# A change to a kernel

A Trainium2 kernel in raw Bass. Each change is traced through the code before it is run; then its result is given, and at the end why.

## The inputs

The reference program's inputs, by name, type and shape:

~~~text
x: float32 [12500, 64]
src: int32 [212500]
dst: int32 [212500]
edge_attr_64: float32 [212500, 64]
edge_weight: float32 [212500]
L0_gnn_Wf1: float32 [64, 64]
L0_gnn_bf1: float32 [64]
L0_gnn_Wf2: float32 [64, 64]
L0_gnn_bf2: float32 [64]
L0_gnn_Wl: float32 [64, 64]
L0_gnn_bl: float32 [64]
L0_gnn_gamma: float32 [64]
L0_gnn_beta: float32 [64]
L1_gnn_W1: float32 [64, 64]
L1_gnn_b1: float32 [64]
L1_gnn_W2: float32 [64, 64]
L1_gnn_b2: float32 [64]
~~~

## The kernel

This version passes the check below. Parts that the changes do not touch are left out, as marked.

~~~python
from contextlib import ExitStack
import concourse.bass as bass
from concourse import mybir
F32 = mybir.dt.float32
BF16 = mybir.dt.bfloat16
I32 = mybir.dt.int32
ALU = mybir.AluOpType
ACT = mybir.ActivationFunctionType
AX = mybir.AxisListType
P = 128
D = 64
T = 8
S = 4
TQ = 4
ROWS_Q = TQ * P
PARTS = 3
SHARE = 2
LOADS = 4
W = D + 1
FAR = float(1 << 20)
# ... lines 21 to 26 stand in the diff
LEVELS = 7
SW = 3 * D + 2
TAIL = 64
def sizes(n_nodes, n_edges):
    blocks = -(-n_nodes // P)
    blocks_padded = -(-blocks // T) * T
    groups = -(-n_edges // (P * T))
# ... lines 34 to 37 left out
def program(nc, n_nodes, n_edges, x, src, dst, dst_next, ew, rbf, w, out, wxh_rows, x1_rows, sorted_rows, q_block_row,
            seed_rows, rel_rows, region_rows, run_rows, key_rows, part_rows):
    NB, NBP, NG, NQ = sizes(n_nodes, n_edges)
# ... lines 41 to 50 left out
    with ctx:
        def sb(name, shape, dt=F32):
            return ctx.enter_context(nc.sbuf_tensor(name, shape, dt))
# ... lines 54 to 110 left out
        hi_s, lo_s, hi_d, lo_d, far = (
# ... lines 112 to 123 left out
        node_iota = sb("node_iota", [P, 2])
# ... lines 125 to 131 left out
        node_1, block_row, extra_row, flag_f, low, high, bad = (scalars[:, k:k + 1] for k in range(7))
# ... lines 133 to 139 left out
        row_i = sb("row_i", [P, 2], I32)
        row_f = sb("row_f", [P, 2])
        onehot = [sb(f"onehot{u}", [P, T, NB], BF16) for u in range(2)]
        masked = sb("masked", [P, T, NB])
        run = sb("run", [P, NB])
        base = sb("base", [P, NB])
        cnt = [sb(f"cnt{k}", [P, NB]) for k in range(3)]
# ... lines 147 to 153 stand in the diff
        in_t = sb("in_t", [P, T * D])
        hid_t = sb("hid_t", [P, T * D])
        f_s = sb("f_s", [P, T, D])
        iota_i = f_s.rearrange("p t d -> p (t d)")[:, 0:2 * P].bitcast(I32)
        rest = sb("rest", [P, T * D])
        q_rows = [tmp_space[:, u * 4 * TQ * W:(u + 1) * 4 * TQ * W].rearrange("p (q t w) -> p q t w", q=4, t=TQ)
                  for u in range(LOADS)]
# ... lines 161 to 182 left out
        FZ = (CAP - KEEP) // P * RW // 2
        fill_zeros = spaces[0][:, 2 * NT + NC * P // 2:2 * NT + NC * P // 2 + FZ]
        next_i = spaces[0][:, 2 * NT + NC * P // 2 + FZ:3 * NT + NC * P // 2 + FZ].bitcast(I32)
# ... lines 186 to 190 left out
        def count_of(i, j, back=0):
            return i * S + (S + 1 + j - back)
        def seed(e, *sems, n=S):
            for s in sems:
                e.sem_inc(s, n)
        def stepper(e, s, n=0):
            n = [n]
            def step(ins):
                ins.then_inc(s, 1)
                n[0] += 1
                e.wait_ge(s, n[0])
# ... lines 202 to 211 left out
        def counting(layer, hi):
# ... lines 213 to 223 left out
            def vector(e):
# ... lines 225 to 247 left out
                step(e.tensor_tensor(pair.rearrange("p (b t) -> p b t", t=T),
                                     ps_cnt[0:M, 0:8 * T].rearrange("p (b t) -> p b t", t=T),
                                     at_block[:, None, :].broadcast_to([M, 8, T]), ALU.mult))
                step(e.tensor_reduce(at_block, pair.rearrange("p (b t) -> p b t", t=T), AX.X, ALU.add))
                step(e.tensor_scalar(block_of, iota[0:M, 0:NA], row_f[0:M, 1:2], None, ALU.is_equal))
                step(e.tensor_tensor(spread.rearrange("p (a b) -> p a b", b=8),
                                     block_of.unsqueeze(2).broadcast_to([M, NA, 8]),
                                     at_block[:, None, :].broadcast_to([M, NA, 8]), ALU.mult))
                e.wait_ge(c_tot, 2)
                step(e.tensor_copy(cnt[0][:, :], ps_rank[:, 0:NB]))
                step(e.tensor_scalar(cnt[0][:, :], cnt[0][:, :], float(ROWS_Q - 1), None, ALU.add))
# ... lines 259 to 276 left out
                step(e.tensor_scalar(run[:, :], b[:, :], float(ROWS_Q), None, ALU.mult))
            n_spread = 6 + 4 + 5
            n_steps = n_spread + 6 + 2 * (NB - 1).bit_length() + 5
            def tensor(e):
                seed(e, *c_mm, n=1)
# ... lines 282 to 305 left out
        w_t, w_ev, w_f, w_b, w_add, w_hi, w_r1, w_mid, w_lo = (
            first(f"wxh_{k}") for k in ("t", "ev", "f", "b", "add", "hi", "r1", "mid", "lo"))
# ... lines 308 to 316 left out
        def set_up():
# ... lines 318 to 320 left out
            with nc.Block() as block:
                @block.gpsimd
                def _(e):
# ... lines 324 to 335 left out
                    e.affine_select(out=tri[:, :], in_=ones[:, :], compare_op=ALU.is_gt, fill=0.0,
                                    base=0, pattern=[[1, P]], channel_multiplier=-1).then_inc(s_const, 1)
                    e.affine_select(out=before8[:, :, :], in_=before8[:, :, :], compare_op=ALU.is_gt, fill=0.0,
                                    base=0, pattern=[[1, T], [-1, T]], channel_multiplier=0).then_inc(s_const, 1)
                    e.wait_ge(w_add, GN)
                    e.dma_start(wxh_rows.rearrange("(b p) d -> p b d", p=P), wxh_f).then_inc(w_out, 16)
                    e.wait_ge(w_out, 16)
                @block.sync
                def _(e):
                    for t, a in ((src_i, src), (dst_i, dst), (next_i, dst_next), (ew_s, ew)):
# ... lines 346 to 355 stand in the diff
                        e.wait_ge(w_lo, g + 1)
                        e.dma_start(part_rows[g * T * P:(g + 1) * T * P, :].rearrange("(b p) w -> p b w", p=P),
                                    wxh[:, g * T:(g + 1) * T, :, :].rearrange("p b c d -> p b (c d)")).then_inc(w_parts, 16)
                    e.wait_ge(s_fill, 48)
                    e.wait_ge(w_parts, 16 * GN)
                @block.scalar
                def _(e):
# ... lines 363 to 412 left out
                def _(e):
# ... lines 414 to 418 left out
                    step(e.tensor_copy(node_iota[:, :], node_iota_i[:, :]))
                    e.wait_ge(s_in, 64)
                    for a, hi, lo in ((src_i, hi_s, lo_s), (dst_i, hi_d, lo_d)):
# ... lines 422 to 425 left out
                    step(e.tensor_scalar(far[:, :], hi_s[:, :], float(NB), FAR, ALU.is_ge, ALU.mult))
# ... lines 427 to 429 left out
                    step(e.tensor_scalar(below, dst_f, float(NB * P), None, ALU.is_lt))
                    step(e.tensor_tensor(below, below, dst_f, ALU.mult))
                    step(e.tensor_reduce(ends[1][:, 0:NG], grouped(below), AX.X, ALU.max))
                    n = 0
                    for k, op in enumerate((ALU.min, ALU.max)):
                        for c in range(NGC):
# ... lines 436 to 438 left out
                            step(e.tensor_scalar(diag[:, :], ident[:, :], col[:, 0:1], None, ALU.mult))
# ... lines 440 to 443 left out
                    step(e.tensor_scalar(diag[:, :], ident[:, :], bad, None, ALU.mult))
# ... lines 445 to 450 left out
                    step(e.tensor_reduce(low, ps_h[:, P:2 * P], AX.X, ALU.max))
                    step(e.scalar_tensor_tensor(out=sorted_i[:, :], in0=low, scalar=0.5, in1=flag_f,
                                                op0=ALU.is_lt, op1=ALU.mult))
                    step(e.tensor_scalar(first, first, float((NB - 1) * P), None, ALU.min))
# ... lines 455 to 476 left out
                    step(e.scalar_tensor_tensor(out=moved, in0=hi_s, scalar=1.0, in1=below, op0=ALU.add, op1=ALU.mult))
                    last_blocks = grouped(hi_d[:, :])[:, :, T - 1:T]
                    step(e.tensor_copy(octet_blocks[:, :, 0:1], first_blocks))
                    step(e.scalar_tensor_tensor(out=octet_blocks[:, :, 1:2], in0=last_blocks, scalar=1.0,
                                                in1=grouped(below)[:, :, T - 1:T], op0=ALU.add, op1=ALU.mult))
                    step(e.tensor_scalar(octet_blocks[:, :, 1:2], octet_blocks[:, :, 1:2], -1.0, None, ALU.add))
                    step(e.tensor_copy(block_iota[:, :, :], iota[:, 0:NB].unsqueeze(2).broadcast_to([P, NB, T])))
                    step(e.tensor_tensor(not_tri[:, :], ones[:, :], tri[:, :], ALU.subtract))
                    step(e.tensor_copy(iota_rep[:, :, :], iota[:, 1:P + 1].unsqueeze(2).broadcast_to([P, P, RUN])))
                    step(e.tensor_scalar(node_1, node_iota[:, 0:1], 1.0, None, ALU.add))
# ... lines 487 to 493 stand in the diff
            in_, d_, x_, u_ = (shared_sem(f"reload_{k}") for k in ("in", "d", "x", "u"))
            word = tmp_space[:, 0:NT].bitcast(I32)
            gate = only_if(flag_of(layer), False)
            with nc.Block() as block:
                @block.sync
                @gate
# ... lines 500 to 508 left out
                def _(e):
                    step = stepper(e, d_)
                    e.wait_ge(in_, 48)
                    for a, hi, lo in ((src_i, hi_s, lo_s), (dst_i, hi_d, lo_d)):
# ... lines 513 to 516 left out
                    step(e.tensor_scalar(far[:, :], hi_s[:, :], float(NB), FAR, ALU.is_ge, ALU.mult))
# ... lines 518 to 529 left out
        def messages(layer, hi, lo, idx, table):
# ... lines 531 to 533 left out
            xg, sc = ([sem(f"m{layer}_{k}_{j}") for j in range(S)] for k in ("xg", "sc"))
            ld = [shared_sem(f"m_ld_{j}") for j in range(S)]
            pad = shared_sem("m_pad")
            gi, m, lo_w, oh, rk, bs, rn, ww, pr, pr2, c1, c2, c3, po, tr, ev, h1, si, f2, f1 = (
                shared_sem(f"m_{k}") for k in (
                    "gi", "m", "lo", "oh", "rk", "bs", "rn", "ww", "pr", "pr2", "c1", "c2", "c3", "po",
                    "tr", "ev", "h1", "si", "f2", "f1"))
            gate = only_if(flag_of(layer), False)
            passes = NG // S
            tiles = lambda i, j: bass.ds(i * (S * T) + j * T, T)
            def sync(e):
                r = rbf.rearrange("(g p t) k -> g p (t k)", p=P, t=T)
                with e.Fori(0, passes) as i:
                    for j in range(S):
                        e.wait_ge(tr, count_of(i, j, S))
                        e.dma_start(rbf_s[j], r[bass.ds(i * S + j, 1), :, :].rearrange("g p n -> (g p) n")
                                    ).then_inc(ld[j], 16)
            def scalar(e):
                with e.Fori(0, passes) as i:
                    for j in range(S):
                        if layer == 0:
                            e.wait_ge(h1, count_of(i, j, 1))
                            e.wait_ge(tr, count_of(i, j))
                            e.copy(in_t[:, :], ps_t[:, :]).then_inc(ev, 1)
                        e.wait_ge(sc[j], i * (16 * T) + 16 * T)
                        e.copy(rows[j][:, :, D], lo[:, tiles(i, j)]).then_inc(lo_w, 1)
                        if layer == 0:
                            e.wait_ge(f2, count_of(i, j, 1))
                            e.wait_ge(h1, count_of(i, j))
                            e.activation(hid_t[:, :], ps_h[:, :], ACT.Silu, bias=wts["bf1"][:, 0:1]).then_inc(si, 1)
                if layer == 0:
                    e.copy(agg[:, :, :], xs[:, :, :])
            def tensor(e):
                with e.Fori(0, passes) as i:
                    for j in range(S):
                        if layer == 0:
                            e.wait_ge(ld[j], i * 16 + 16)
                            e.wait_ge(ev, count_of(i, j, 1))
# ... lines 572 to 574 left out
                            last.then_inc(tr, 1)
                        e.wait_ge(rn, count_of(i, j, 1))
                        e.wait_ge(oh, count_of(i, j))
# ... lines 578 to 583 left out
                        last.then_inc(rk, 1)
                        if layer:
                            continue
                        e.wait_ge(si, count_of(i, j, 1))
                        e.wait_ge(ev, count_of(i, j))
                        e.matmul(ps_h[:, :], wts["wf1"][:, :], in_t[:, :], start=True, stop=True).then_inc(h1, 1)
                        e.wait_ge(f1, count_of(i, j, 1))
                        e.wait_ge(si, count_of(i, j))
# ... lines 592 to 594 left out
                        last.then_inc(f2, 1)
            def vector(e):
                with e.Fori(0, passes) as i:
                    for j in range(S):
                        at = tiles(i, j)
                        e.wait_ge(m, count_of(i, j, S))
                        e.tensor_copy(gidx[j][:, :], idx[:, at]).then_inc(gi, 1)
                        e.wait_ge(rk, count_of(i, j, 2))
                        e.wait_ge(ww, count_of(i, j, 2))
                        e.tensor_tensor(onehot[j % 2][:, :, :], hi[:, at].unsqueeze(2).broadcast_to([P, T, NB]),
                                        iota[:, None, 0:NB].broadcast_to([P, T, NB]), ALU.is_equal).then_inc(oh, 1)
                        e.wait_ge(c3, count_of(i, j, 1))
                        e.tensor_tensor(same[:, :, :], hi[:, at].unsqueeze(2).broadcast_to([P, T, T]),
                                        hi[:, at].unsqueeze(1).broadcast_to([P, T, T]), ALU.is_equal).then_inc(c1, 1)
                        e.wait_ge(c1, count_of(i, j))
                        e.tensor_tensor(same[:, :, :], same[:, :, :], before8[:, :, :], ALU.mult).then_inc(c2, 1)
                        e.wait_ge(po, count_of(i, j, 1))
                        e.wait_ge(c2, count_of(i, j))
                        e.tensor_reduce(same8[:, :], same[:, :, :], AX.X, ALU.add).then_inc(c3, 1)
                        e.wait_ge(ww, count_of(i, j, 1))
                        e.wait_ge(rn, count_of(i, j, 1))
                        e.wait_ge(rk, count_of(i, j))
                        e.tensor_tensor(base[:, :], run[:, :], ps_rank[:, 0:NB], ALU.add).then_inc(bs, 1)
                        e.wait_ge(bs, count_of(i, j))
                        e.tensor_tensor(run[:, :], run[:, :], ps_cnt[:, 0:NB], ALU.add).then_inc(rn, 1)
                        e.wait_ge(pr, count_of(i, j, 1))
                        e.tensor_tensor(masked[:, :, :], onehot[j % 2][:, :, :],
                                        base[:, None, :].broadcast_to([P, T, NB]), ALU.mult).then_inc(ww, 1)
                        e.wait_ge(c3, count_of(i, j))
                        e.wait_ge(ww, count_of(i, j))
                        e.tensor_reduce(rank8[:, :], masked[:, :, :], AX.X, ALU.add).then_inc(pr, 1)
                        e.wait_ge(pr, count_of(i, j))
                        e.tensor_tensor(rank8[:, :], rank8[:, :], same8[:, :], ALU.add).then_inc(pr2, 1)
                        e.wait_ge(sc[j], i * (16 * T) + 16 * T)
                        e.wait_ge(pr2, count_of(i, j))
                        e.tensor_tensor(pos[j][:, :], rank8[:, :], far[:, at], ALU.add).then_inc(po, 1)
                        if layer == 0:
                            e.wait_ge(m, count_of(i, j, 1))
                            e.wait_ge(f2, count_of(i, j))
# ... lines 634 to 639 left out
                        e.tensor_tensor(rows[j][:, :, 0:D], rows_in, other, ALU.mult).then_inc(m, 1)
            def gpsimd(e):
# ... lines 642 to 644 left out
                for j in range(S):
                    e.dma_start(seed_rows[j:j + 1, :], zeros[0:1, 0:16]).then_inc(sc[j], 16 * T)
                for j in range(S):
                    e.wait_ge(sc[j], 16 * T)
                def gather(j, i):
# ... lines 650 to 652 left out
                    for t in range(T):
                        e.indirect_dma_start(
                            out=gathered[j][:, t, :], out_offset=None, in_=table,
                            in_offset=bass.IndirectOffsetOnAxis(ap=gidx[j][:, t:t + 1], axis=0),
                            bounds_check=n_nodes - 1, oob_is_err=False).then_inc(xg[j], 16)
                def scatter(j, i):
                    e.wait_ge(m, count_of(i, j))
                    e.wait_ge(lo_w, count_of(i, j))
                    e.wait_ge(po, count_of(i, j))
                    e.sem_inc(s_go, 1)
                    for t in range(T):
                        e.indirect_dma_start(
                            out=sorted_rows, out_offset=bass.IndirectOffsetOnAxis(ap=pos[j][:, t:t + 1], axis=0),
                            in_=rows[j][:, t, :], in_offset=None,
                            bounds_check=NQ * ROWS_Q - 1, oob_is_err=False).then_inc(sc[j], 16)
# ... lines 668 to 677 left out
                for j in range(S):
                    e.wait_ge(sc[j], 16 * T * (passes + 1))
                for j in range(S):
                    e.wait_ge(xg[j], 16 * T * passes)
            with nc.Block() as block:
                def part(seeds, body):
                    def run_(e):
                        seed(e, *seeds)
# ... lines 686 to 689 left out
                block.scalar(part((ev, si, lo_w), scalar))
                block.tensor(part((rk, tr, h1, f2), tensor))
                block.vector(part((gi, oh, c1, c2, c3, bs, rn, ww, pr, pr2, po, f1, m), vector))
# ... lines 693 to 695 left out
        def sorted_messages():
            own = stage_sems(0)
            found = carve(0, (S, T * RW // 2), (S, T * D), (S, PARTS * D // 2))
            rows_f = [a.rearrange("p (t w) -> p t w", t=T) for a in found[0:S]]
            rows_b = [a.bitcast(BF16).rearrange("p (t w) -> p t w", t=T) for a in found[0:S]]
            rbf_s = found[S:2 * S]
            near = [a.bitcast(BF16) for a in found[2 * S:3 * S]]
            counts = ps_rank[:, 0:NB * TQ]
            base_ps = ps_rank[:, NB * TQ:NB * (TQ + 1)]
            filters_t, product = f_s[:, :, :].rearrange("p t d -> p (t d)"), rest[:, :]
            window_half = lambda j, h: window_t[:, j % 2, :].rearrange("p (q h n) -> p h q n", h=2, n=P)[:, h, :, :]
            msg, left = (a[:, 0:T * D].rearrange("p (t d) -> p t d", d=D) for a in (ps_cnt, ps_agg[1]))
# ... lines 708 to 717 stand in the diff
            gate = only_if(sorted_i, True)
            def after(body, i, j, by=1):
                body(i + (j + by) // S, (j + by) % S)
            with nc.Block() as block:
                @block.sync
                @cleared(1)
                @gate
                def _(e):
                    r = rbf.rearrange("(g p t) k -> g p (t k)", p=P, t=T)
                    q = rel_rows[0:NT, :].rearrange("(g t) p -> g (t p)", t=T)
                    with e.Fori(0, passes) as i:
                        for j in range(S):
                            e.wait_ge(tr, count_of(i, j, S))
                            e.dma_start(rbf_s[j], r[bass.ds(i * S + j, 1), :, :].rearrange("g p n -> (g p) n")
                                        ).then_inc(ld[j], 16)
                            e.wait_ge(wi, count_of(i, j, 2))
# ... lines 734 to 736 left out
                            e.wait_ge(xw, count_of(i, j, S))
# ... lines 738 to 744 left out
                def _(e):
                    seed(e, ev, si, fe, hw, mw)
                    def inputs(i, j):
                        e.wait_ge(h1, count_of(i, j, 1))
                        e.wait_ge(tr, count_of(i, j))
                        e.copy(in_t[:, :], ps_t[:, :]).then_inc(ev, 1)
                    def hidden(i, j):
                        e.wait_ge(f2, count_of(i, j, 1))
                        e.wait_ge(h1, count_of(i, j))
                        e.activation(hid_t[:, :], ps_h[:, :], ACT.Silu, bias=wts["bf1"][:, 0:1]).then_inc(si, 1)
                    def filters(i, j):
                        e.wait_ge(m, count_of(i, j, 1))
                        e.wait_ge(f2, count_of(i, j))
                        e.activation(filters_t, ps_f[:, :], ACT.Identity, bias=wts["bf2_col"][:, 0:1]).then_inc(fe, 1)
                    def high_part(i, j):
                        e.wait_ge(sc[j], i * (16 * T) + 16 * T)
                        e.wait_ge(bk, count_of(i, j))
                        e.copy(rows_b[j][:, :, 0:D], msg).then_inc(hw, 1)
                    def middle_part(i, j):
                        e.wait_ge(r1, count_of(i, j))
                        e.copy(rows_b[j][:, :, D:2 * D], left).then_inc(mw, 1)
# ... lines 766 to 789 left out
                def _(e):
                    seed(e, rk, tr, h1, f2, xw, bk)
                    empty = block_iota[:, :, :].rearrange("p n t -> p (n t)")[:, 0:PAIRS]
                    e.matmul(ps_pairs[0:NB, 0:PAIRS], zeros[:, 0:NB], empty, start=True, stop=False).then_inc(f_zero, 1)
                    def inputs(i, j):
                        e.wait_ge(ld[j], i * 16 + 16)
                        e.wait_ge(ev, count_of(i, j, 1))
# ... lines 797 to 799 left out
                        last.then_inc(tr, 1)
                    def hidden(i, j):
                        e.wait_ge(si, count_of(i, j, 1))
                        e.wait_ge(ev, count_of(i, j))
                        e.matmul(ps_h[:, :], wts["wf1"][:, :], in_t[:, :], start=True, stop=True).then_inc(h1, 1)
                    def blocks(i, j):
                        e.wait_ge(ww, count_of(i, j, 1))
                        for t in range(0, T, TQ):
                            e.matmul(counts, not_tri[:, :], onehot_n((j + 1) % 2)[:, :, t:t + TQ], start=(t == 0), stop=False)
                        e.wait_ge(oh, count_of(i, j))
                        for t in range(0, T, TQ):
                            e.matmul(counts, tri[:, :], onehot_n(j % 2)[:, :, t:t + TQ], start=False, stop=(t + TQ == T))
                        e.wait_ge(ob, count_of(i, j))
# ... lines 813 to 815 left out
                        last = e.matmul(ps_pairs[0:NB, NB * TQ:PAIRS], block_of_octet[j % 2][:, 1, :], moved[:, tiles(i, j)],
                                        start=False, stop=False)
                        last.then_inc(rk, 1)
                    def nodes(i, j):
                        e.wait_ge(nl[j], i * 16 + 16)
                        e.wait_ge(m, count_of(i, j, 1))
                        e.wait_ge(wi, count_of(i, j))
# ... lines 823 to 826 left out
                        last.then_inc(xw, 1)
                    def outputs(i, j):
                        e.wait_ge(fe, count_of(i, j, 1))
                        e.wait_ge(si, count_of(i, j))
                        e.matmul(ps_f[:, :], wts["wf2"][:, :], hid_t[:, :], start=True, stop=True).then_inc(f2, 1)
                    def back(i, j):
                        e.wait_ge(hw, count_of(i, j, 1))
                        e.wait_ge(r1, count_of(i, j, 1))
# ... lines 835 to 837 left out
                        last.then_inc(bk, 1)
# ... lines 839 to 854 left out
                    e.wait_ge(ww, S * passes + S)
                    for t in range(0, T, TQ):
                        last = e.matmul(counts, not_tri[:, :], onehot_n((S - 1) % 2)[:, :, t:t + TQ],
                                        start=(t == 0), stop=(t + TQ == T))
                    last.then_inc(f_all, 1)
                    e.matmul(ps_pairs[0:NB, 0:PAIRS], zeros[:, 0:NB], empty, start=False, stop=True).then_inc(f_zero, 1)
# ... lines 861 to 867 stand in the diff
                        e.tensor_tensor(onehot_n(j % 2), hi_s[:, tiles(i, j)].unsqueeze(1).broadcast_to([P, NB, T]),
                                        block_iota[:, :, :], ALU.is_equal).then_inc(oh, 1)
                        e.tensor_tensor(block_of_octet[j % 2][:, :, :], iota[:, None, 0:NB].broadcast_to([P, 2, NB]),
                                        octet_blocks[:, bass.ds(i * S + j, 1), :].rearrange("p g k -> p (g k)").unsqueeze(2)
                                        .broadcast_to([P, 2, NB]), ALU.is_equal).then_inc(ob, 1)
                    def node_window(i, j):
                        e.wait_ge(rl[j], i * 16 + 16)
                        e.wait_ge(xw, count_of(i, j, 2))
                        e.tensor_scalar(window_t[:, j % 2, :], rel_bc[j % 2][:, :],
                                        node_iota[:, 0:1], None, ALU.is_equal).then_inc(wi, 1)
                    def earlier(i, j):
                        at = tiles(i, j)
                        e.wait_ge(c3, count_of(i, j, 1))
                        e.tensor_tensor(same[:, :, :], hi_s[:, at].unsqueeze(2).broadcast_to([P, T, T]),
                                        hi_s[:, at].unsqueeze(1).broadcast_to([P, T, T]), ALU.is_equal).then_inc(c1, 1)
                        e.wait_ge(sc[j], i * (16 * T) + 16 * T)
                        e.tensor_copy(rows_f[j][:, :, RW // 2 - 2:RW // 2], meta_f[:, at, :]).then_inc(me, 1)
                        e.wait_ge(c1, count_of(i, j))
                        e.tensor_tensor(same[:, :, :], same[:, :, :], before8[:, :, :], ALU.mult).then_inc(c2, 1)
                    def positions(i, j):
                        e.wait_ge(po, count_of(i, j, 1))
                        e.wait_ge(c2, count_of(i, j))
                        e.tensor_reduce(same8[:, :], same[:, :, :], AX.X, ALU.add).then_inc(c3, 1)
                        e.wait_ge(ww, count_of(i, j, 1))
                        e.wait_ge(rk, count_of(i, j))
                        e.wait_ge(ba, count_of(i, j, 1))
                        e.tensor_reduce(run[:, :], counts.rearrange("p (n t) -> p n t", t=TQ), AX.X, ALU.add).then_inc(bs, 1)
                        e.wait_ge(pr, count_of(i, j, 1))
                        e.wait_ge(bs, count_of(i, j))
                        e.tensor_tensor(base_ps, base_ps, run[:, :], ALU.add).then_inc(ba, 1)
                        e.wait_ge(ba, count_of(i, j))
                        e.tensor_tensor(masked_n, onehot_n(j % 2), base_ps.unsqueeze(2).broadcast_to([P, NB, T]),
                                        ALU.mult).then_inc(ww, 1)
                        e.wait_ge(c3, count_of(i, j))
                        e.wait_ge(ww, count_of(i, j))
                        e.tensor_reduce(rank8[:, :], masked_n.rearrange("p n t -> p t n"), AX.X, ALU.add).then_inc(pr, 1)
# ... lines 904 to 914 stand in the diff
                        e.wait_ge(xw, count_of(i, j))
                        e.tensor_tensor(product, ps_x[:, :], filters_t, ALU.mult).then_inc(m, 1)
                    def rest_part(i, j):
                        e.wait_ge(lw, count_of(i, j, 1))
                        e.wait_ge(hw, count_of(i, j))
                        e.tensor_tensor(left, msg, rows_b[j][:, :, 0:D], ALU.subtract).then_inc(r1, 1)
                    def low_part(i, j):
                        e.wait_ge(mw, count_of(i, j))
                        e.tensor_tensor(rows_b[j][:, :, 2 * D:3 * D], left, rows_b[j][:, :, D:2 * D],
                                        ALU.subtract).then_inc(lw, 1)
# ... lines 925 to 949 left out
                    step(e.tensor_reduce(low, run[:, 0:NB - 1], AX.X, ALU.min))
                    step(e.tensor_scalar(flag_f, high, float(CAP) + 0.5, None, ALU.is_lt))
                    step(e.scalar_tensor_tensor(out=local_i[:, :], in0=low, scalar=float(KEEP) - 0.5, in1=flag_f,
                                                op0=ALU.is_gt, op1=ALU.mult))
                @block.gpsimd
                @gate
                def _(e):
                    for j in range(S):
# ... lines 958 to 965 stand in the diff
                        e.wait_ge(po, count_of(i, j))
                        e.sem_inc(s_go, 1)
# ... lines 968 to 975 stand in the diff
                    for j in range(S):
                        e.wait_ge(sc[j], 16 * T * (passes + 1))
        KW = -(-NB * CAPT // P) * P
        keys = edges_space[:, 0:KW].bitcast(BF16).rearrange("p (k n) -> p k n", k=2)
        ew_k = edges_space[:, KW:KW + NB * CAPT]
        run_row = edges_space[:, KW + NB * CAPT:KW + NB * CAPT + NB].bitcast(I32)
        valid = edges_space[:, KW + NB * CAPT + NB:KW + NB * CAPT + NB + NB * RUN // 2].bitcast(BF16).rearrange(
# ... lines 983 to 986 left out
        def region_sums():
            own = stage_sems(1)
            R = 4
            ring_f = [tmp_space[:, u * (CAPT * RW // 2):(u + 1) * (CAPT * RW // 2)] for u in range(R)]
            ring_b = [a.bitcast(BF16).rearrange("p (t w) -> p t w", w=RW) for a in ring_f]
            ring_t = [a.rearrange("p (t w) -> p t w", w=RW // 2) for a in ring_f]
# ... lines 993 to 1009 left out
            ld = [own(f"b_ld{u}") for u in range(R)]
            kc, kd, oh, mm, red, ad, d_, tab, tot, pt = (
                own(f"b_{k}") for k in ("kc", "kd", "oh", "mm", "red", "ad", "d", "tab", "tot", "pt"))
# ... lines 1013 to 1017 left out
            with nc.Block() as block:
                @block.sync
                @cleared(0)
                @gate
                def _(e):
                    for b in range(NB):
# ... lines 1024 to 1030 stand in the diff
                def _(e):
                    for b in range(NB):
                        to = slice(b * CAPT, (b + 1) * CAPT)
                        e.wait_ge(ld[b % R], 16 * (b // R + 1))
                        e.copy(keys[:, :, to], ring_b[b % R][:, :, 3 * D:3 * D + 2].rearrange("p t k -> p k t")).then_inc(kc, 1)
                        e.copy(ew_k[:, to], ring_t[b % R][:, :, RW // 2 - 1]).then_inc(kd, 1)
                @block.tensor
                @gate
                def _(e):
                    for b in range(NB):
# ... lines 1041 to 1056 left out
                        e.wait_ge(oh, b + 1)
                        if b >= R:
                            e.wait_ge(red, b - R + 1)
                        for t in range(CAPT):
                            last = e.matmul(ps_sum[b % R][:, 0:PARTS * D], places[b % 2][:, :, t],
                                            ring_b[b % R][:, t, 0:PARTS * D], start=(t == 0), stop=(t == CAPT - 1))
# ... lines 1063 to 1065 left out
                def _(e):
                    step = stepper(e, d_)
                    e.memset(keys[:, :, NB * CAPT:KW], 0.0)
                    def pair_counts():
# ... lines 1070 to 1075 left out
                        step(e.tensor_scalar(late_counts, late_counts, -1.0, None, ALU.mult))
                    def counts():
# ... lines 1078 to 1088 left out
                        step(e.tensor_scalar(extras, pairs, (LEVELS + 1) * RUN + 0.5, 4.0 * EXTRA, ALU.is_gt, ALU.mult))
                        for k in range(LEVELS):
                            step(e.scalar_tensor_tensor(out=extras, in0=pairs, scalar=(k + 1) * RUN + 0.5, in1=extras,
                                                        op0=ALU.is_gt, op1=ALU.add))
                        step(e.tensor_copy(extras_b, extras))
                    def places_of_extras():
# ... lines 1095 to 1102 left out
                        step(e.tensor_tensor(chosen, chosen, not_past, ALU.mult))
                        step(e.tensor_copy(mains[:, :, 0], starts))
                        step(e.tensor_copy(mains[:, :, 1], pairs))
                        step(e.tensor_scalar(ranks, ranks, -1.0, float(RUN), ALU.add, ALU.mult))
# ... lines 1107 to 1115 left out
                    def sums(b):
                        e.wait_ge(mm, b + 1)
                        e.tensor_reduce(agg[:, b, :], by_part(ps_sum[b % R]), AX.X, ALU.add).then_inc(red, 1)
                    for b in range(NB):
# ... lines 1120 to 1130 left out
                        e.tensor_tensor(places[b % 2],
                                        keys[:, 0:1, b * CAPT:(b + 1) * CAPT].broadcast_to([P, P, CAPT]),
                                        iota_rep[:, :, 0:CAPT], ALU.is_equal).then_inc(oh, 1)
# ... lines 1134 to 1193 left out
        def source_rows():
            own = stage_sems(0)
            KB, OB = 3, 3
            U = CAPT // 2
            key_bc = [spaces[1][:, u * (CAP // 2):(u + 1) * (CAP // 2)].bitcast(BF16) for u in range(KB)]
            at = KB * CAP // 2
# ... lines 1200 to 1210 left out
            ld, st = [own(f"g_ld{u}") for u in range(KB)], [own(f"g_st{u}") for u in range(OB)]
            oh, mm, m, hw, r1, mw, lw, dw, z_ = (own(f"g_{k}") for k in ("oh", "mm", "m", "hw", "r1", "mw", "lw", "dw", "z"))
# ... lines 1213 to 1215 left out
            with nc.Block() as block:
# ... lines 1217 to 1219 left out
                def _(e):
                    def load(b):
                        if b >= KB:
                            e.wait_ge(oh, 2 * (b - KB) + 2)
                        e.dma_start(key_bc[b % KB], key_rows[b * CAPT:(b + 1) * CAPT, :].rearrange("(o t) p -> o (t p)", o=1)
                                    .broadcast_to([P, CAP])).then_inc(ld[b % KB], 16)
                    for b in range(KB):
                        load(b)
                    for b in range(NB):
                        if b + KB < NB:
                            load(b + KB)
                        e.wait_ge(lw, 2 * b + 2)
                        e.wait_ge(dw, b + 1)
                        e.dma_start(run_rows[b * CAP:(b + 1) * CAP, :].rearrange("(p t) w -> p (t w)", p=P),
                                    rows_d[b % OB]).then_inc(st[b % OB], 16)
                    for u in range(OB):
                        e.wait_ge(st[u], 16 * len(range(u, NB, OB)))
                @block.vector
                @gate
                def _(e):
                    def select(n):
# ... lines 1241 to 1244 left out
                        e.tensor_scalar(which[n % 2], key_bc[b % KB][:, (n % 2) * U * P:(n % 2 + 1) * U * P], node_1, None,
                                        ALU.is_equal).then_inc(oh, 1)
                    def multiply(n):
                        e.wait_ge(mm, n + 1)
                        if n >= 2:
                            e.wait_ge(hw, n - 1)
                            e.wait_ge(r1, n - 1)
                        e.tensor_tensor(msg[n % 2], ps_rows[n % 2],
                                        ew_k[:, n * U:(n + 1) * U].unsqueeze(2).broadcast_to([P, U, D]),
                                        ALU.mult).then_inc(m, 1)
                    def low_part(n):
                        e.wait_ge(mw, n + 1)
                        to = rows_b[n // 2 % OB][:, half(n), :]
                        e.tensor_tensor(to[:, :, 2 * D:3 * D], left[n % 3], to[:, :, D:2 * D], ALU.subtract).then_inc(lw, 1)
# ... lines 1259 to 1269 left out
                def _(e):
                    for n in range(NU):
                        e.wait_ge(oh, n + 1)
# ... lines 1273 to 1281 left out
                def _(e):
                    def high_part(n):
                        b = n // 2
                        if n % 2 == 0:
                            if b >= OB:
                                e.wait_ge(st[b % OB], 16 * (b // OB))
# ... lines 1288 to 1291 left out
                        e.copy(rows_b[b % OB][:, half(n), 0:D], msg[n % 2]).then_inc(hw, 1)
                    def middle_part(n):
                        e.wait_ge(r1, n + 1)
                        e.copy(rows_b[n // 2 % OB][:, half(n), D:2 * D], left[n % 3]).then_inc(mw, 1)
# ... lines 1296 to 1302 left out
                def _(e):
                    e.memset(flat[:, 0:OB * CAPT * SW // 2], 0.0).then_inc(z_, 1)
                    for n in range(NU):
                        e.wait_ge(hw, n + 1)
                        if n >= 3:
                            e.wait_ge(lw, n - 2)
                        e.tensor_tensor(left[n % 3], msg[n % 2], rows_b[n // 2 % OB][:, half(n), 0:D],
                                        ALU.subtract).then_inc(r1, 1)
        def run_sums():
            own = stage_sems(1)
            R = 5
# ... lines 1314 to 1323 left out
            xg = [sem(f"t_xg{u}") for u in range(R)]
            pl, oh, mm, red, ad = (own(f"t_{k}") for k in ("pl", "oh", "mm", "red", "ad"))
            gate = only_if(near_i, True)
            with nc.Block() as block:
# ... lines 1328 to 1330 left out
                def _(e):
                    def gather(c):
                        if c >= R:
                            e.wait_ge(mm, c - R + 1)
                        e.sem_inc(s_go, 1)
                        e.indirect_dma_start(
                            out=ring_d[c % R], out_offset=None, in_=run_rows,
                            in_offset=bass.IndirectOffsetOnAxis(ap=run_row[:, c:c + 1], axis=0),
                            bounds_check=NB * CAP, oob_is_err=False).then_inc(xg[c % R], 16)
                    for c in range(R):
                        gather(c)
                    for c in range(NB):
                        e.wait_ge(red, c + 1)
                        e.tensor_tensor(agg[:, c, :], agg[:, c, :], x1[:, c, :], ALU.add).then_inc(ad, 1)
                        if c + R < NB:
                            gather(c + R)
                @block.vector
                @gate
                def _(e):
# ... lines 1350 to 1353 left out
                    for c in range(NB):
                        e.wait_ge(xg[c % R], 16 * (c // R + 1))
                        if c >= 2:
                            e.wait_ge(oh, c - 1)
                        e.tensor_tensor(place[c % 2], ring_b[c % R][:, :, 3 * D], valid[:, c, :], ALU.mult).then_inc(pl, 1)
# ... lines 1359 to 1361 left out
                        e.tensor_tensor(places[c % 2], place[c % 2].unsqueeze(1).broadcast_to([P, P, RUN]),
                                        iota_rep[:, :, :], ALU.is_equal).then_inc(oh, 1)
# ... lines 1364 to 1368 left out
                def _(e):
                    for c in range(NB):
                        e.wait_ge(oh, c + 1)
                        if c >= 4:
                            e.wait_ge(red, c - 3)
                        for t in range(RUN):
                            last = e.matmul(ps_sum[c % 4][:, 0:PARTS * D], places[c % 2][:, :, t],
                                            ring_b[c % R][:, t, 0:PARTS * D], start=(t == 0), stop=(t == RUN - 1))
                        last.then_inc(mm, 1)
        def reduce_rows(layer):
# ... lines 1379 to 1390 left out
            oh, mm, ev, ac, p1, p2, p3, r1, r1_v = (
                shared_sem(f"r_{k}") for k in ("oh", "mm", "ev", "ac", "p1", "p2", "p3", "r1", "r1_v"))
# ... lines 1393 to 1403 left out
            with nc.Block() as block:
                @block.sync
                @only
                def _(e):
                    r = sorted_rows.rearrange("(c q p t) w -> c p q (t w)", q=4, p=P, t=TQ)
                    with e.Fori(0, passes) as i:
                        for u in range(LOADS):
                            e.wait_ge(oh, pair(i, 2 * u + 1, 2 * LOADS))
# ... lines 1412 to 1418 left out
                def _(e):
                    seed(e, p1, p2, ev, n=LOADS)
# ... lines 1421 to 1424 left out
                    def second_part(i, u):
                        e.wait_ge(r1, slot(i, u))
                        e.wait_ge(r1_v, slot(i, u))
                        e.copy(parts[u][1], left[u]).then_inc(p2, 1)
                    def take_sums(i, u):
                        e.wait_ge(ac, group(i, 4 * u + 3, 8))
                        e.wait_ge(mm, pair(i, 2 * u + 1))
                        e.copy(sums[u % 2], slot_sums(u)).then_inc(ev, 1)
# ... lines 1433 to 1448 left out
                def _(e):
                    seed(e, r1, n=LOADS)
                    seed(e, ac, n=4 * LOADS)
                    def first_part(i, u):
                        e.wait_ge(p3, slot(i, u, LOADS))
                        e.wait_ge(p1, slot(i, u))
                        e.tensor_tensor(left[u][:, pool_tiles, :], data[u][:, pool_tiles, :],
                                        parts[u][0][:, pool_tiles, :], ALU.subtract).then_inc(r1, 1)
                    def add(i, u):
# ... lines 1458 to 1460 left out
                        e.wait_ge(ev, slot(i, u))
# ... lines 1462 to 1477 left out
                def _(e):
                    seed(e, mm, n=2 * LOADS)
                    with e.Fori(0, passes) as i:
                        for u in range(LOADS):
                            e.wait_ge(p3, slot(i, u))
                            e.wait_ge(ev, slot(i, u, 2))
                            for k in range(2):
                                e.wait_ge(oh, pair(i, 2 * u + k))
# ... lines 1486 to 1494 left out
                def _(e):
                    seed(e, oh, n=2 * LOADS)
                    seed(e, p3, r1_v, n=LOADS)
# ... lines 1498 to 1502 left out
                    def rows_onehot(i, u, k):
                        e.wait_ge(mm, pair(i, 2 * u + k, 2))
                        place = q_rows[u][:, 2 * k:2 * k + 2, :, D:D + 1]
                        e.tensor_tensor(q_onehot[k],
                                        place.rearrange("p q t w -> p (q t) w").broadcast_to([P, 2 * TQ, P]),
                                        iota[:, None, 0:P].broadcast_to([P, 2 * TQ, P]), ALU.is_equal).then_inc(oh, 1)
# ... lines 1509 to 1522 left out
        def center(e, step, at):
# ... lines 1524 to 1526 left out
            step(e.tensor_scalar(mean, mean, 1.0 / D, None, ALU.mult))
# ... lines 1528 to 1532 left out
        def scale(e, step, to, at):
            step(e.reciprocal(stat[0][:, at], stat[1][:, at]))
            by = stat[0][:, at].unsqueeze(2).broadcast_to([P, at.stop - at.start, D])
            return e.tensor_tensor(to[:, at, :], agg[:, at, :], by, ALU.mult)
# ... lines 1537 to 1543 left out
        def node_update():
# ... lines 1545 to 1551 left out
            with nc.Block() as block:
# ... lines 1553 to 1594 left out
                def _(e):
                    step = stepper(e, g_)
                    for c, at in enumerate(chunks):
# ... lines 1598 to 1600 left out
                        step(e.tensor_tensor(a, a, bc(wts["gamma"], at), ALU.mult))
# ... lines 1602 to 1624 left out
        def node_mlp():
            own = stage_sems(0)
            d_, t_, ev, h1, re, f2, f1, b_, cen, sq, var, rt, nrm, o_ = (own(f"n1_{k}") for k in (
                "d", "t", "ev", "h1", "re", "f2", "f1", "b", "cen", "sq", "var", "rt", "nrm", "o"))
# ... lines 1629 to 1631 left out
            with nc.Block() as block:
# ... lines 1633 to 1638 left out
                def _(e):
                    step = stepper(e, d_)
                    def add_and_center(g):
                        e.wait_ge(f2, g + 1)
# ... lines 1643 to 1655 left out
                def _(e):
                    def transposes(g):
                        e.wait_ge(ev, g)
# ... lines 1659 to 1662 left out
                    def products(g):
                        e.wait_ge(re, g)
                        e.wait_ge(ev, g + 1)
                        e.matmul(ps_h[:, :], wts["w1"][:, :], in_t[:, :], start=True, stop=True).then_inc(h1, 1)
# ... lines 1667 to 1673 left out
                        last.then_inc(f2, 1)
# ... lines 1675 to 1678 left out
                def _(e):
                    def hidden(g):
                        e.wait_ge(h1, g)
                        e.wait_ge(t_, g + 1)
                        e.activation(in_t[:, :], ps_t[:, :], ACT.Copy).then_inc(ev, 1)
                        e.wait_ge(f2, g)
                        e.wait_ge(h1, g + 1)
# ... lines 1686 to 1704 left out
        count_again(0, hi_s)
        messages(0, hi_s, lo_s, dst_i, wxh_rows)
# ... lines 1707 to 1718 left out
def kernel(x, src, dst, edge_attr_64, edge_weight, L0_gnn_Wf1, L0_gnn_bf1, L0_gnn_Wf2, L0_gnn_bf2, L0_gnn_Wl,
# ... lines 1720 to 1725 left out
    NB, NBP, NG, NQ = sizes(n_nodes, n_edges)
# ... lines 1727 to 1752 left out
    ap = {k: nc.dram_tensor(k, a.shape, mybir.dt.from_np(a.dtype), kind="ExternalInput").ap() for k, a in arrays.items()}
    out = nc.dram_tensor("out", (NB * P, D), F32, kind="ExternalOutput").ap()
    wxh_rows = nc.dram_tensor("wxh_rows", (NBP * P, D), F32).ap()
    part_rows = nc.dram_tensor("part_rows", (NBP * P, PARTS * D), BF16).ap()
    x1_rows = nc.dram_tensor("x1_rows", (NB * P, D), F32).ap()
    sorted_rows = nc.dram_tensor("sorted_rows", (NQ * ROWS_Q, W), F32).ap()
# ... lines 1759 to 1765 stand in the diff
            {k: ap[f"w_{k}_dram"] for k in w}, out, wxh_rows, x1_rows, sorted_rows, q_block_row, seed_rows, rel_rows,
            region_rows, run_rows, key_rows, part_rows)
    r = run_bass_kernel_spmd(nc, [arrays], core_ids=[0])
    return r.results[0]["out"][:n_nodes]
~~~

## The check

Each version is built for the chip and then run in the instruction-level simulator with its race detector on. The run must end, and the outputs must be finite and agree with the reference within bounds. A version can fail by a data race, a semaphore race, a deadlock, NaN or inf, wrong values, a read of memory that it has not written, or a refusal by the build. The simulator fills memory that was never written with NaN and refuses most reads of bytes that still belong to an earlier tile.

## Change 1, to the kernel above

~~~diff
--- before.py
+++ after.py
@@ -21,6 +21,7 @@
 CAPT = 18
 CAP = CAPT * P
 KEEP = 15 * P
+STRIDE = CAP + T
 RW = 3 * D + 4
 RUN = 26
 EXTRA = 30
@@ -147,7 +148,6 @@
         cnt_i = sb("cnt_i", [P, NB], I32)
         same = sb("same", [P, T, T])
         same8 = sb("same8", [P, T])
-        over = sb("over", [P, T])
         rank8 = sb("rank8", [P, T])
         pos = [sb(f"pos{j}", [P, T], I32) for j in range(S)]
         gidx = [sb(f"gidx{j}", [P, T], I32) for j in range(S)]
@@ -346,10 +346,10 @@
                         e.dma_start(t[:, :], a).then_inc(s_in, 16)
                     e.dma_start(xs[:, :, :], x.rearrange("(b p) d -> p b d", p=P)).then_inc(s_x, 16)
                     e.wait_ge(s_zero, 1)
-                    regions = region_rows[0:(NB - 1) * CAP, :].rearrange("(b r) w -> b r w", r=CAP)[:, KEEP:CAP, :]
+                    regions = region_rows[0:(NB - 1) * STRIDE, :].rearrange("(b r) w -> b r w", r=STRIDE)[:, KEEP:CAP, :]
                     e.dma_start(regions.rearrange("b (p k) w -> p b (k w)", p=P),
                                 fill_zeros[:, None, :].broadcast_to([P, NB - 1, FZ])).then_inc(s_fill, 16)
-                    e.dma_start(region_rows[(NB - 1) * CAP:NB * CAP, :].rearrange("(p c k) w -> p c (k w)", p=P, k=FZ // (RW // 2)),
+                    e.dma_start(region_rows[(NB - 1) * STRIDE:(NB - 1) * STRIDE + CAP, :].rearrange("(p c k) w -> p c (k w)", p=P, k=FZ // (RW // 2)),
                                 fill_zeros[:, None, :].broadcast_to([P, CAPT // (FZ // (RW // 2)), FZ])).then_inc(s_fill, 16)
                     e.dma_start(run_rows[NB * CAP:NB * CAP + TAIL, :], fill_zeros[0:TAIL, 0:SW // 2].bitcast(BF16)).then_inc(s_fill, 16)
                     for g in range(GN):
@@ -487,7 +487,7 @@
                     step(e.tensor_scalar(block_row, node_iota[:, 0:1], float(CAP), None, ALU.mult))
                     step(e.tensor_scalar(extra_row, node_iota[:, 0:1], float(EXTRA), float(RUN), ALU.is_lt, ALU.mult))
                     step(e.tensor_tensor(extra_row, extra_row, node_iota[:, 0:1], ALU.mult))
-                    step(e.scalar_tensor_tensor(out=start_f, in0=hi_s, scalar=float(CAP), in1=far, op0=ALU.mult, op1=ALU.add))
+                    step(e.tensor_scalar(start_f, hi_s, float(NB), float(STRIDE), ALU.min, ALU.mult))
                     step(e.memset(onehot[1][:, :, :], 0.0))
                     step(e.memset(ps_rank[:, NB * TQ:NB * (TQ + 1)], 0.0))
         def reload(layer):
@@ -708,10 +708,10 @@
             masked_n = masked[:, :, :].rearrange("p t n -> p (t n)").rearrange("p (n t) -> p n t", t=T)
             ld, rl, nl = ([own(f"f_{k}_{j}") for j in range(S)] for k in ("ld", "rl", "nl"))
             sc = [sem(f"f_sc_{j}") for j in range(S)]
-            tr, ev, h1, si, f2, fe, bk, xw, wi, oh, rk, c1, c2, c3, bs, ww, pr, pr2, po, m, hw, r1, mw, lw, me, ov, st, ob, ba = (
+            tr, ev, h1, si, f2, fe, bk, xw, wi, oh, rk, c1, c2, c3, bs, ww, pr, pr2, po, m, hw, r1, mw, lw, me, ob, ba = (
                 own(f"f_{k}") for k in (
                     "tr", "ev", "h1", "si", "f2", "fe", "bk", "xw", "wi", "oh", "rk", "c1", "c2", "c3", "bs", "ww",
-                    "pr", "pr2", "po", "m", "hw", "r1", "mw", "lw", "me", "ov", "st", "ob", "ba"))
+                    "pr", "pr2", "po", "m", "hw", "r1", "mw", "lw", "me", "ob", "ba"))
             f_end, f_zero, f_all = own("f_end"), own("f_zero"), own("f_all")
             passes = NG // S
             tiles = lambda i, j: bass.ds(i * (S * T) + j * T, T)
@@ -861,7 +861,7 @@
                 @block.vector
                 @gate
                 def _(e):
-                    seed(e, oh, ob, wi, c1, c2, c3, bs, ba, ww, pr, pr2, ov, st, po, m, r1, lw, me)
+                    seed(e, oh, ob, wi, c1, c2, c3, bs, ba, ww, pr, pr2, po, m, r1, lw, me)
                     def block_onehot(i, j):
                         e.wait_ge(rk, count_of(i, j, 1))
                         e.wait_ge(ww, count_of(i, j, 2))
@@ -904,11 +904,8 @@
                         e.wait_ge(pr, count_of(i, j))
                         e.tensor_tensor(rank8[:, :], rank8[:, :], same8[:, :], ALU.add).then_inc(pr2, 1)
                         e.wait_ge(pr2, count_of(i, j))
-                        e.tensor_scalar(over[:, :], rank8[:, :], CAP - 0.5, FAR, ALU.is_gt, ALU.mult).then_inc(ov, 1)
-                        e.wait_ge(ov, count_of(i, j))
-                        e.tensor_tensor(over[:, :], over[:, :], start_f[:, tiles(i, j)], ALU.add).then_inc(st, 1)
-                        e.wait_ge(st, count_of(i, j))
-                        e.tensor_tensor(pos[j][:, :], rank8[:, :], over[:, :], ALU.add).then_inc(po, 1)
+                        e.scalar_tensor_tensor(out=pos[j][:, :], in0=rank8[:, :], scalar=float(CAP), in1=start_f[:, tiles(i, j)],
+                                               op0=ALU.min, op1=ALU.add).then_inc(po, 1)
                     def products(i, j):
                         e.wait_ge(bk, count_of(i, j, 1))
                         e.wait_ge(fe, count_of(i, j))
@@ -958,8 +955,6 @@
                         e.dma_start(seed_rows[j:j + 1, :], zeros[0:1, 0:16]).then_inc(sc[j], 16 * T)
                     for j in range(S):
                         e.wait_ge(sc[j], 16 * T)
-                    last_row = e.alloc_register("last_row")
-                    e.reg_mov(last_row, NB * CAP - 1)
                     def scatter(i, j):
                         e.wait_ge(lw, count_of(i, j))
                         e.wait_ge(me, count_of(i, j))
@@ -968,8 +963,7 @@
                         for t in range(T):
                             e.indirect_dma_start(
                                 out=region_rows, out_offset=bass.IndirectOffsetOnAxis(ap=pos[j][:, t:t + 1], axis=0),
-                                in_=rows_f[j][:, t, :], in_offset=None,
-                                bounds_check=last_row, oob_is_err=False).then_inc(sc[j], 16)
+                                in_=rows_f[j][:, t, :], in_offset=None).then_inc(sc[j], 16)
                     with e.Fori(0, passes) as i:
                         for j in range(S):
                             scatter(i, j)
@@ -1024,7 +1018,7 @@
                         if b >= R:
                             e.wait_ge(mm, b - R + 1)
                             e.wait_ge(kd, b - R + 1)
-                        e.dma_start(ring_f[b % R], region_rows[b * CAP:(b + 1) * CAP, :].rearrange("(p t) w -> p (t w)", p=P)
+                        e.dma_start(ring_f[b % R], region_rows[b * STRIDE:b * STRIDE + CAP, :].rearrange("(p t) w -> p (t w)", p=P)
                                     ).then_inc(ld[b % R], 16)
                 @block.scalar
                 @gate
@@ -1759,7 +1753,7 @@
     q_block_row = nc.dram_tensor("q_block_row", (1, -(-NQ // P) * P), I32).ap()
     seed_rows = nc.dram_tensor("seed_rows", (S, 16), BF16).ap()
     rel_rows = nc.dram_tensor("rel_rows", (-(-NG * T // P) * P, P), BF16).ap()
-    region_rows = nc.dram_tensor("region_rows", (NB * CAP, RW // 2), F32).ap()
+    region_rows = nc.dram_tensor("region_rows", (NB * STRIDE + T, RW // 2), F32).ap()
     run_rows = nc.dram_tensor("run_rows", (NB * CAP + TAIL, SW), BF16).ap()
     key_rows = nc.dram_tensor("key_rows", (-(-NB * CAPT // P) * P, P), BF16).ap()
     program(nc, n_nodes, n_edges, ap["x"], ap["src"], ap["dst"], ap["dst_next"], ap["ew"], ap["rbf"],
~~~

### Trace

1. Hunks in order.
 - Constants: `STRIDE = CAP + T` = 18*128 + 8 = 2312.
 - SBUF: tile `over`, [P, 8] fp32, is removed.
 - `set_up` sync: both zero fills of `region_rows` use `STRIDE` block starts.
 - `set_up` vector: `start_f` becomes min(hi_s, NB) * STRIDE, without `far`.
 - `sorted_messages`: semaphores `ov` and `st` leave the allocation and the vector seed.
 - `positions`: three vector instructions become one `scalar_tensor_tensor` that writes `pos[j]` and increments `po`.
 - Pool: register `last_row` goes, and the scatter loses `bounds_check` and `oob_is_err`.
 - `region_sums` sync: loads start at b*2312.
 - DRAM: `region_rows` has NB*2312 + 8 rows of 98 fp32.

2. Fill shapes. `RW` = 196 and `RW // 2` = 98. `FZ` = 384 // 128 * 196 // 2 = 294, three rows. The first fill takes `region_rows[0:(NB - 1) * STRIDE, :]`, which divides by r=2312 into NB-1 blocks, and keeps rows 1920 to 2303. Those 384 rows split as p=128, k=3. Inside a block they are contiguous, so `(k w)` merges to 294 words and matches `fill_zeros`. The last fill covers exactly 2304 rows from (NB-1)*2312, as p=128, c=6, k=3; the source broadcasts over `CAPT // 3` = 6. Both shapes agree, and both increments stay under `s_fill`, whose total of 48 is still awaited.

3. Does any reader meet a row that nobody writes? The load for block b takes rows b*2312 to b*2312+2303. Block 0 gives 0..2303, block 1 gives 2312..4615, and the last begins at (NB-1)*2312. For b < NB-1 the fill supplies local rows 1920..2303, and the scatter must supply 0..1919. The selector still requires `low` above `float(KEEP) - 0.5` over `run[:, 0:NB - 1]`, so at least 1920 edges exist there. The final block is filled completely. Local rows 2304..2311 are unfilled and no printed load touches them. The eight tail rows are likewise never loaded. The region is covered.

4. New `start_f`. For hi_s = 0, 1, NB-1 it gives 0, 2312, (NB-1)*2312. For hi_s >= NB the min gives NB, hence NB*2312. The operand order of `tensor_scalar(..., float(NB), float(STRIDE), ALU.min, ALU.mult)` is min first and then multiply. Input and output are the same-sized per-edge views as in the replaced instruction, and `step` waits after it. Values are whole numbers, exact in fp32 below 2^24, as the Trainium skill states on VectorE integer arithmetic. `far` is still computed and read by `messages`. `block_row` keeps `CAP`, which belongs to `run_rows`, whose size and slices keep `CAP`.

5. New position formula: (rank8 min CAP) + start. Rank 0 in block 1 gives 2312. Rank 2303 gives 4615, the last loaded row. Rank 2304 gives 4616, local row 2304, unused. Rank 3000 also gives 4616, so overflow never enters block 2 at 4624. Formerly such rows were pushed by `FAR` past the bound. With an overflow, `high` fails the `CAP + 0.5` test, so `local_i` is 0 and the regions are not chosen.

6. Can an edge with hi_s >= NB go past the tensor now that no `bounds_check` is passed? Its `onehot_n` compare is against `block_iota` 0..NB-1, so all entries are 0 and the masked sum is 0. `base_ps` is zeroed in `set_up` and accumulates finite counts, so 0 times it is 0. `rank8` is then `same8`, a sum over `before8` of equal slots: at most 7 for eight slots. The position lies in NB*2312 .. NB*2312+7, and the tensor ends at NB*2312+8. The largest index is the last row, so removal of the bound leaves no stray address.

7. Semaphores around the fused instruction. It waits on `pr2`, after the add into `rank8`. It reads `start_f`, finished in `set_up`. Its write to `pos[j]` follows `earlier`, which waits `sc[j]` at i*128+128: 128 for i=0 from the seed, 256 for i=1 after eight scatters, and so on to the last pass. The next `rank8` rewrite is in the next `positions`, which opens with `po` at `count_of(i, j, 1)`. For i=0, j=0 that is 4, met by the seed; j=1 needs 5, met by this instruction. The `ov` and `st` waits protected only `over`, which has gone. No printed line still uses either name in this stage; lines 925 to 949 are left out.

8. Legality. `scalar_tensor_tensor` on VectorE with two SBUF inputs and an immediate has the same form as others in the code. All start at partition 0, so the quadrant hazard the Trainium skill describes does not apply. The output is I32 in SBUF, as before, with integral values. The Pool scatter without a bound is a shorter call; `rows_f[j][:, t, :]` is 98 words against rows of 98 words.

9. Do several scatters now write one row with nothing between? Likely yes, for invalid edges: two partitions with a fully invalid octet both send t=0 to NB*2312. Formerly these writes were dropped. The Trainium skill (DMA page) says that repeated destination indices in a plain scatter leave one writer's data. That data is never read, so values cannot depend on the winner. Whether the detector compares dynamic destination rows between scatters is not settled by the code; valid edges always had distinct rows. This is the one open danger, a write-write race on the discard rows.

10. Weighing. Layout, coverage, bounds, arithmetic and waits all close. The riskiest new access is the scatter of invalid edges without `bounds_check`. Its range is closed by `same8` being at most 7 together with `(NB * STRIDE + T, RW // 2)`. Its overlap on discard rows is harmless to values and only possibly reported as a race. The forecast is a pass, with a data race as the main alternative.

Verdict before the run: it passes the check (chance of passing: 70 in 100).

### Result

The version failed with a data race.

~~~text
RaceCondition: Single-core race (core 0)
WRITE(region_rows) without proper synchronization with prior op WRITE(region_rows) that updates f_sc_3 to 6672, but this WRITE only waited on f_sc_3 >= 6656. Both are SDMA packets (numbered per (queue, engine) ring, over the whole run, in the order their producers registered them): prior is packets on SWDGE queue 0 (qPoolDynamic) engines 8,9,10,11,12,13,14,15 (#1661 on engine 0); current is packet #1665 on SWDGE queue 0 (qPoolDynamic) engine 8: one is a single packet on engine 8 and the other is sprayed over several engines, of which that one is not known to move, alone, the bytes both touch,  [cut]
Prior Instruction I-2098 :  PL DMACopy out=[dt.float32@region_rows_set:[[98, 226584], [1, 98]]] in=[dt.float32@x1_space_set+2352:[[6656, 128], [1, 98]], dt.int32@pos3_set:[[8, 128], [1, 1]], R[Pool_last_index_2096]] queue=qPoolDynamic mode=Copy oob_is_err=True cce_op=AluOpType.bypass single_packet=False ant_dge_precooked=False  update:S[f_sc_3]+=16
Current Instruction I-2110 :  PL DMACopy out=[dt.float32@region_rows_set:[[98, 226584], [1, 98]]] in=[dt.float32@x1_space_set+2744:[[6656, 128], [1, 98]], dt.int32@pos3_set+4:[[8, 128], [1, 1]], R[Pool_last_index_2108]] queue=qPoolDynamic mode=Copy oob_is_err=True cce_op=AluOpType.bypass single_packet=False ant_dge_precooked=False  update:S[f_sc_3]+=16
~~~

## Why change 1 failed

Another version passed the same check. Against the failing version:

~~~diff
--- before.py
+++ after.py
@@ -488,6 +488,8 @@
                     step(e.tensor_scalar(extra_row, node_iota[:, 0:1], float(EXTRA), float(RUN), ALU.is_lt, ALU.mult))
                     step(e.tensor_tensor(extra_row, extra_row, node_iota[:, 0:1], ALU.mult))
                     step(e.tensor_scalar(start_f, hi_s, float(NB), float(STRIDE), ALU.min, ALU.mult))
+                    step(e.tensor_scalar(low, node_iota[:, 0:1], T / FAR, None, ALU.mult))
+                    step(e.scalar_tensor_tensor(out=start_f, in0=far, scalar=low, in1=start_f, op0=ALU.mult, op1=ALU.add))
                     step(e.memset(onehot[1][:, :, :], 0.0))
                     step(e.memset(ps_rank[:, NB * TQ:NB * (TQ + 1)], 0.0))
         def reload(layer):
@@ -1753,7 +1755,7 @@
     q_block_row = nc.dram_tensor("q_block_row", (1, -(-NQ // P) * P), I32).ap()
     seed_rows = nc.dram_tensor("seed_rows", (S, 16), BF16).ap()
     rel_rows = nc.dram_tensor("rel_rows", (-(-NG * T // P) * P, P), BF16).ap()
-    region_rows = nc.dram_tensor("region_rows", (NB * STRIDE + T, RW // 2), F32).ap()
+    region_rows = nc.dram_tensor("region_rows", (NB * STRIDE + P * T, RW // 2), F32).ap()
     run_rows = nc.dram_tensor("run_rows", (NB * CAP + TAIL, SW), BF16).ap()
     key_rows = nc.dram_tensor("key_rows", (-(-NB * CAPT // P) * P, P), BF16).ap()
     program(nc, n_nodes, n_edges, ap["x"], ap["src"], ap["dst"], ap["dst_next"], ap["ew"], ap["rbf"],
~~~

The message pairs two scatters of one group. I-2098 uses column 0 of `pos3` and I-2110 column 4 (+4 elements; the source is 392 words on, four 98-word rows). 6656 = 51*128 + 128, so both belong to i=51, j=3. The second waited only for the previous pass, not for the 6672 that the first brings.

The deciding rule, from the skill's DMA page, is that two DMAs on one queue that write the same bytes are unordered without a completion wait. Rows that scatters write with no such wait between them must therefore differ.

226584 = 98*2312 + 8, so NB is 98 and the discard rows are 226576 to 226583. Invalid edges of every partition get `NB*STRIDE + same8`, and `same8` counts only earlier slots of the same partition. A partition with slot 0 invalid writes row 226576 at t=0. One whose first invalid slot is 4 writes it at t=4. The inputs give that boundary in the last group, as 212500 = 207*1024 + 66*8 + 4; the message prints no rows.

The passing kernel sent these edges past `last_row`, where they were dropped. The repair adds FAR * p*T/FAR = 8p to `start_f` and enlarges the tensor to `P * T` tail rows. This cures collisions between partitions in a group. Overlapping groups, or unequal invalid `hi_s` in one partition, could still share a row (not run).

No printed load reads the discard rows, so by the code a chip's results are unharmed; only the checker objects.

The trace in hindsight. Step 9 reached the danger but not the pair. It named a t=0 clash inside one DMA, never t=0 against t=4 of one group. Step 6 had supplied the means: a partition that turns invalid at slot 4 has `same8` 0 there, the row another partition wrote at t=0.

Step 9 then left open whether the detector compares dynamic rows. The passing kernel answers it: its eight scatters per group also have no wait between them and share the destination `region_rows`, yet pass, so distinct rows were what kept them clean. Step 10 assumed that data nobody reads would probably not be reported, although the check fails a version for a data race and makes no exception for data that nobody reads.

The clause "valid edges always had distinct rows" is true of the rows that the old kernel wrote, but it does not carry over to the new one: by step 5 itself, ranks 2304 and 3000 both go to 4616. The passing version keeps that clamp, so it retains this possible overlap (not run). The bounds, coverage and `po` counts of the trace recount correctly.

To carry over. When a scatter's dropped out-of-bounds indices are redirected to real discard rows, check that those rows are distinct across partitions, slots and all scatters in flight together, even if nothing reads them.
